# A change to a kernel

A Trainium2 kernel in raw Bass. Each change is traced through the code before it is run; then its result is given, and at the end why.

## The inputs

From the reference program:

~~~python
kernel_name = 'mk_gnn_ffn_d1_gnn_r8_b2bea6'
~~~

The reference program's inputs, by name, type and shape:

~~~text
x: float32 [1250, 512]
src: int32 [20000]
dst: int32 [20000]
edge_attr_64: float32 [20000, 64]
L0_gnn_W1: float32 [1088, 512]
L0_gnn_b1: float32 [512]
L0_gnn_W2: float32 [512, 512]
L0_gnn_b2: float32 [512]
L0_gnn_W3: float32 [1024, 512]
L0_gnn_b3: float32 [512]
L0_gnn_W4: float32 [512, 512]
L0_gnn_b4: float32 [512]
L0_gnn_gamma: float32 [512]
L0_gnn_beta: float32 [512]
L0_ffn_gate_weight: float32 [16, 512]
L0_ffn_w1: float32 [16, 256, 512]
L0_ffn_w2: float32 [16, 512, 256]
~~~

## The kernel

This version passes the check below. Parts that the changes do not touch are left out, as marked.

~~~python
from contextlib import ExitStack
import concourse.bass as bass
from concourse import mybir
F32 = mybir.dt.float32
F32R = mybir.dt.float32r
I32 = mybir.dt.int32
ALU = mybir.AluOpType
ACT = mybir.ActivationFunctionType
AX_X = mybir.AxisListType.X
NODES, HID, EDGES, EDIM = 1250, 512, 20000, 64
EXPERTS, FFN = 16, 256
P = 128
NB = 125
NE = NB + 1
BLOCKS = NODES // NB
# ... lines 16 to 22 stand in the diff
X_MAX = 20.75
EXP_LN_SET = "natural_log_exp_and_others"
NO_NODE = 1 << 20
TOP_K = 2
ROW_PARTS = (slice(0, 112), slice(112, NB))
# ... lines 28 to 33 stand in the diff
    def inc(self, ins):
        self.n += 1
        ins.then_inc(self.sem, 1)
    def wait(self):
        self.eng.wait_ge(self.sem, self.n)
    def step(self, ins):
        self.inc(ins)
        self.wait()
def f32(ap):
    return ap.bitcast(F32)
def need(eng, sem, n):
    if not isinstance(n, int) or n > 0:
        eng.wait_ge(sem, n)
def item(i, c, slots=2, unroll=None):
# ... lines 48 to 51 left out
def steps(eng, step, first, last, lo, hi, unroll=2):
    for s in range(first, lo):
        step(0, s)
    with eng.Fori(0, (hi - lo + 1) // unroll) as i:
        for a in range(unroll):
            step(i, lo + a)
    for s in range(hi + 1, last + 1):
        step(0, s)
def gnn_ffn_kernel(nc, x, src, dst, edge_attr, W1, b1, W2, b2, W3, b3, W4, b4, gamma, beta, gate_w, w1, w2, out):
    top = ExitStack()
    with top:
        def dram(name, shape, dt):
# ... lines 64 to 71 stand in the diff
            return ctx.enter_context(nc.sbuf_tensor(name, shape, dt))
        ident = sb("ident", [P, P], F32)
        ones = sb("ones", [P, P], F32)
# ... lines 75 to 79 left out
        agg = sb("agg", [NB, BLOCKS, HID], F32)
        tri = sb("tri", [NB, NB], F32)
        lg = sb("lg", [NB, BLOCKS, 2 * EXPERTS], F32)
        node_ctx = ExitStack()
        xn_all = sb("xn_all", [NB, BLOCKS, HID], F32, node_ctx)
        w_raw = sb("w_raw", [P, 2 * KC, HID], F32, node_ctx)
        w1h = w3h = sb("w1h_w3h", [P, 2 * KC, HID], F32R, node_ctx)
        w1l = w3l = sb("w1l_w3l", [P, 2 * KC, HID], F32R, node_ctx)
        edge_ctx = ExitStack()
        W2h = sb("W2h", [P, KC, HID], F32R, edge_ctx)
# ... lines 90 to 98 stand in the diff
        edge_ctx.close()
        x1_all = agg
# ... lines 101 to 103 left out
def prologue(nc, T):
    x, src, dst, edge_attr = T["x"], T["src"], T["dst"], T["edge_attr"]
    W1, W2 = T["W1"], T["W2"]
# ... lines 107 to 116 stand in the diff
            return ctx.enter_context(nc.sbuf_tensor(name, shape, dt))
        def pb(name, shape, dt=F32):
# ... lines 119 to 135 left out
        rs = sb("rs", [NB, 4, BLOCKS], F32)
# ... lines 137 to 164 stand in the diff
        ps_b = pb("ps_b", [P, 2, 512])
# ... lines 166 to 172 stand in the diff
        a_stored = [sem(f"a_stored{k}") for k in range(2)]
        b_stored = [sem(f"b_stored{k}") for k in range(2)]
# ... lines 175 to 180 stand in the diff
        def _(sp):
            x_rows = x.rearrange("(i p) d -> p i d", p=NB)
            for k in range(BLOCKS // 2):
                for rows in ROW_PARTS:
                    sp.dma_start(x_raw[rows, 2 * k:2 * k + 2, :], x_rows[rows, 2 * k:2 * k + 2, :]).then_inc(x_in[k], 16)
# ... lines 186 to 196 left out
            def step(i, c):
                t, k, _ = item(i, c - 1)
                if within(t, BLOCKS):
                    sp.wait_ge(S["a_out"], t + 1)
                    for rows in ROW_PARTS:
                        sp.dma_start(src_rows[bass.ds(t, 1), rows].rearrange("a p d -> (a p) d"), tabs[rows, k, 0, :]).then_inc(a_stored[k], 16)
                    sp.wait_ge(S["b_out"], t + 1)
                    for rows in ROW_PARTS:
                        sp.dma_start(dst_rows[bass.ds(t, 1), rows].rearrange("a p d -> (a p) d"), tabs[rows, k, 1, :]).then_inc(b_stored[k], 16)
# ... lines 206 to 210 left out
        def _(pool):
            nc.gpsimd.memset(next_i[:], NO_NODE).then_inc(S["next_set"], 1)
            c = Count(pool, S["pool_step"])
            c.inc(nc.gpsimd.memset(ident[:], 0.0))
            c.inc(nc.gpsimd.memset(ones[:], 1.0))
# ... lines 216 to 224 stand in the diff
            c.inc(nc.gpsimd.affine_select(out=tri[:], in_=tri[:], compare_op=ALU.is_gt, fill=0.0, base=0,
# ... lines 226 to 247 stand in the diff
                nc.gpsimd.memset(carrier[:], 0.0).then_inc(S["carried"], 1)
                with pool.If(unsorted > 0):
                    pool.wait_ge(S["pos_ready"], 1)
                    ea_cols = edge_attr.rearrange("(p j) d -> j p d", p=EP)
                    with pool.Fori(0, EJ) as j:
                        pool.dma_start(ea_row[:], ea_cols[bass.ds(j, 1)].rearrange("a p d -> (a p) d")).then_inc(S["scat_in"], 16)
                        nc.gpsimd.tensor_copy(rec_row[:], rec_i[:, bass.ds(j, 1), :].rearrange("p a r -> p (a r)")).then_inc(S["row_ready"], 1)
                        nc.gpsimd.tensor_copy(pos_row[:], pos_i[:, bass.ds(j, 1)]).then_inc(S["row_ready"], 1)
                        pool.wait_ge(S["row_ready"], j * 2 + 2)
                        pool.wait_ge(S["scat_in"], j * 16 + 16)
                        pool.wait_ge(S["carried"], j + 1)
                        nc.gpsimd.tensor_tensor(carrier[0:1, 0:1], carrier[0:1, 1:2], carrier[0:1, 1:2], ALU.add).then_inc(S["carried"], 1)
                        pool.indirect_dma_start(out=ea_scr[:, :], out_offset=bass.IndirectOffsetOnAxis(ap=pos_row[:, 0:1], axis=0),
# ... lines 261 to 270 stand in the diff
                    pool.wait_ge(S["xn_ready"], t + 1)
                    need(pool, S["xt_tr"], t - 1)
                    nc.gpsimd.tensor_copy(xn_op[0:NB, k, :], xn_all[:, bass.ds(t, 1), :].rearrange("p a d -> p (a d)")).then_inc(S["op_ready"], 1)
                if isinstance(i, int) and c == 3:
                    grouped()
# ... lines 276 to 279 left out
            nc.gpsimd.memset(agg[:], 0.0).then_inc(S["pool_step"], 1)
            c.n += 1
            unsorted = pool.value_load(flag_i[0:1, 0:1], min_val=0, max_val=EDGES)
# ... lines 283 to 290 stand in the diff
                act.dma_start(bias_raw[:, n, :], T[b].rearrange("(a n) -> a n", a=1).to_broadcast([2, HID])).then_inc(S["bias_in"], 16)
# ... lines 292 to 326 left out
        def _(dve):
# ... lines 328 to 353 left out
            def bias_rows(first, end, ready):
# ... lines 355 to 358 left out
                nc.vector.scalar_tensor_tensor(out=bias_r[0:2, first:end, :], in0=hi, scalar=row_is1[0:2, 0:1], in1=raw,
                                               op0=ALU.mult, op1=ALU.add).then_inc(S["bias_ready"], 1)
# ... lines 361 to 367 stand in the diff
                dve.wait_ge(S["next_in"], 32)
                c.step(nc.vector.tensor_tensor(below[:, BLOCKS + 1, :], next_i[:], dst_i[:], ALU.is_lt))
                nc.vector.tensor_reduce(out=row_cnt[:], in_=below[:], axis=AX_X, op=ALU.add).then_inc(S["cnt_ready"], 1)
            def first_edges():
                dve.wait_ge(S["cnt_sum"], 1)
# ... lines 373 to 403 stand in the diff
                    for b in range(BLOCKS + 1):
                        ins = nc.vector.tensor_tensor_scan(out=rank[:, b, :], data0=below[:, BLOCKS, :], data1=below[:, b, :],
                                                           initial=row_off[:, b:b + 1], op0=ALU.mult, op1=ALU.add)
                    ins.then_inc(S["rank_step"], 1)
                    dve.wait_ge(S["rank_step"], 1)
                    nc.vector.tensor_tensor(rank[:, 0:BLOCKS, :], rank[:, 1:BLOCKS + 1, :], rank[:, 0:BLOCKS, :], ALU.subtract).then_inc(S["rank_step"], 1)
                    nc.vector.tensor_tensor(below[:, 0:BLOCKS, :], below[:, 1:BLOCKS + 1, :], below[:, 0:BLOCKS, :], ALU.subtract).then_inc(S["rank_step"], 1)
# ... lines 411 to 415 left out
                    nc.vector.tensor_tensor(rank[:, 0:BLOCKS, :], rank[:, 0:BLOCKS, :], below[:, 0:BLOCKS, :], ALU.mult).then_inc(S["rank_step"], 1)
                    dve.wait_ge(S["rank_step"], 5)
                    nc.vector.tensor_reduce(out=pos_f[:], in_=rank[:, 0:BLOCKS, :].rearrange("p b j -> p j b"), axis=AX_X, op=ALU.add).then_inc(S["rank_step"], 1)
                    dve.wait_ge(S["rank_step"], 6)
                    nc.vector.tensor_copy(pos_i[:], pos_f[:]).then_inc(S["pos_ready"], 1)
            def step(i, c):
                t, k, _ = item(i, c)
                if within(t, BLOCKS):
                    dve.wait_ge(S["xT_hi"], t + 1)
                    nc.vector.tensor_tensor(xTl[:, k, :], ps_t[:, k, 0:KC * NE], f32(xTh[:, k, :]), ALU.subtract).then_inc(S["xT_lo"], 1)
                if isinstance(i, int) and c == 0:
                    bias_rows(0, 1, 1)
                    for w in range(KC, KC + KC // 2):
                        dve.wait_ge(S["w1_hi"], w + 1)
                        nc.vector.tensor_tensor(w1l[:, w, :], w1_raw[:, w, :], f32(w1h[:, w, :]), ALU.subtract).then_inc(S["w1_dst_lo"], 1)
                if isinstance(i, int) and c == 1:
# ... lines 432 to 440 stand in the diff
                    need(dve, b_stored[k], used * 32)
                    nc.vector.tensor_copy(tabs[:, k, 1, :], ps_b[0:NB, k, :]).then_inc(S["b_out"], 1)
                if isinstance(i, int) and c == 0:
# ... lines 444 to 454 stand in the diff
            def step(i, c):
# ... lines 456 to 463 left out
                if within(t, BLOCKS):
# ... lines 465 to 467 left out
                    for n, ps, ready, free in ((0, ps_a, "a_ready", "a_out"), (1, ps_b, "b_ready", "b_out")):
# ... lines 469 to 475 left out
                        for q in range(KC):
                            hi, lo = xTh[:, k, q * NE:(q + 1) * NE], xTl[:, k, q * NE:(q + 1) * NE]
# ... lines 478 to 481 left out
                if isinstance(i, int) and c == 2:
# ... lines 483 to 495 stand in the diff
    ctx, sems = ExitStack(), []
    with ctx:
        def sb(name, shape, dt=F32):
            return ctx.enter_context(nc.sbuf_tensor(name, shape, dt))
# ... lines 500 to 516 stand in the diff
        def slots(name, n):
# ... lines 518 to 537 stand in the diff
            for s in range(FIRST, LAST + 1):
                p = s + 5
                if exists(p):
                    k = p % IN
# ... lines 542 to 553 stand in the diff
        @block.gpsimd
        def _(pool):
            for s in range(FIRST, LAST + 1):
# ... lines 557 to 563 stand in the diff
                        pool.indirect_dma_start(out=gath[:, k, j, :], out_offset=None, in_=src_table[:, :],
                                                in_offset=bass.IndirectOffsetOnAxis(ap=idx_sl[:, p % IN, j, 0:1], axis=0)).then_inc(src_gath[k], 16)
                p = s + 1
                if exists(p):
                    k = p % GA
                    pool.wait_ge(*loaded(src_gath, GA, p, 32))
                    for j in range(2):
                        pool.indirect_dma_start(out=gath[:, k, j, :], out_offset=None, in_=dst_table[:, :],
                                                in_offset=bass.IndirectOffsetOnAxis(ap=idx_sl[:, p % IN, j, 1:2], axis=0),
                                                compute_op=ALU.add).then_inc(both_gath[k], 16)
# ... lines 574 to 583 stand in the diff
        def _(act):
            nc.scalar.preload_act_table_set(EXP_LN_SET)
            for s in range(FIRST, LAST + 1):
# ... lines 587 to 618 left out
                if exists(g):
                    act.wait_ge(S["ln2"], g + 1)
# ... lines 621 to 626 stand in the diff
            def add_sums(p, j):
                b = dve.value_load(block_i[0:1, p * 2 + j:p * 2 + j + 1], min_val=0, max_val=BLOCKS - 1)
                row = agg[:, bass.ds(b, 1), :].rearrange("p a d -> p (a d)")
                dve.wait_ge(S["sum_ps"], p + 1)
                if p * 2 + j > 0:
# ... lines 632 to 662 stand in the diff
                        dve.wait_ge(S["lin2_ps"], r - 1)
                    nc.vector.tensor_copy(hTh[:, r % 2], h).then_inc(S["h_hi"], 1)
                if exists(f):
                    dve.wait_ge(S["quot2"], f + 1)
                    nc.vector.scalar_tensor_tensor(out=a3, in0=a3, scalar=1.0, in1=ps_2[:, f % 2],
                                                   op0=ALU.subtract, op1=ALU.mult).then_inc(S["msg_ready"], 1)
# ... lines 669 to 675 stand in the diff
                    nc.vector.tensor_tensor(hTl[:, r % 2], h, f32(hTh[:, r % 2]), ALU.subtract).then_inc(S["h_lo"], 1)
                if exists(g):
# ... lines 678 to 688 stand in the diff
        def _(pe):
# ... lines 690 to 706 left out
            for s in range(FIRST, LAST + 1):
# ... lines 708 to 713 stand in the diff
                    gathered_bank(p, 0)
                    if p >= 5:
                        pe.wait_ge(S["summed"], (p - 4) * 2)
                    gathered_bank(p, 1).then_inc(S["gath_read"], 1)
# ... lines 718 to 720 left out
                if exists(p):
                    for d in range(KC):
                        nc.tensor.matmul(ps_1[:, p % 2, d, :], Wch[:, d * P:(d + 1) * P], eaT[:, p % 2, :], start=False, stop=False, skip_group_check=True)
                        ins = nc.tensor.matmul(ps_1[:, p % 2, d, :], Wcl[:, d * P:(d + 1) * P], eaT[:, p % 2, :], start=False, stop=True, skip_group_check=True)
# ... lines 725 to 739 stand in the diff
                        pe.wait_ge(S["msg_ready"], r - 1)
# ... lines 741 to 747 stand in the diff
                        pe.wait_ge(S["summed"], (n - 5) * 2 + 1)
                    for j in range(2):
                        ins = nc.tensor.transpose(ps_1[:, n % 2, 0, j * P:(j + 1) * P], ea_sl[:, n % IN, j, :], ident[:])
                    ins.then_inc(S["eaT_ps"], 1)
# ... lines 752 to 754 left out
def node_phase(nc, T):
    ident, minus_r, plus_r, bias_r = T["ident"], T["minus_r"], T["plus_r"], T["bias_r"]
    half_col, eps_col, agg, xn_all = T["half_col"], T["eps_col"], T["agg"], T["xn_all"]
    w_raw, w3h, w3l = T["w_raw"], T["w3h"], T["w3l"]
# ... lines 759 to 762 left out
    with ctx:
        def sb(name, shape, dt=F32):
            return ctx.enter_context(nc.sbuf_tensor(name, shape, dt))
# ... lines 766 to 796 left out
        S = {n: sem(n) for n in names}
# ... lines 798 to 802 left out
        FIRST, LAST, LO, HI = -1, BLOCKS + 4, 5, BLOCKS - 2
# ... lines 804 to 811 left out
            def step(i, c):
                z, kz, _ = item(i, c - 3)
                if within(z, BLOCKS):
                    sp.wait_ge(S["xl_ready"], z + 1)
                    for rows in ROW_PARTS:
                        sp.dma_start(xl_rows[bass.ds(z, 1), rows].rearrange("a p d -> (a p) d"), xl_op[rows, kz, :]).then_inc(xl_stored[kz], 16)
                t, k, _ = item(i, c + 1)
                if within(t, BLOCKS):
                    need(sp, S["x1_done"], t - 1)
                    for rows in ROW_PARTS:
                        sp.dma_start(x_sl[rows, k, :], x_rows[bass.ds(t, 1), rows].rearrange("a p d -> (a p) d")).then_inc(x_in[k], 16)
# ... lines 823 to 830 left out
            def step(i, c):
                t, k, _ = item(i, c + 1)
                if within(t, BLOCKS) and not first_tile(t):
                    need(pool, S["cat_ps"], t - 1)
                    nc.gpsimd.tensor_copy(cat_op[0:NB, k, 0:HID], xn_all[:, bass.ds(t, 1), :].rearrange("p a d -> p (a d)"))
                    nc.gpsimd.tensor_copy(cat_op[0:NB, k, HID:2 * HID], agg[:, bass.ds(t, 1), :].rearrange("p a d -> p (a d)")).then_inc(S["op_ready"], 1)
                p, kp, used = item(i, c - 1)
                if within(p, BLOCKS):
                    pool.wait_ge(S["gb_in"], 32)
                    pool.wait_ge(x_in[kp], used * 32 + 32)
                    nc.gpsimd.tensor_tensor(x_sl[:, kp, :], x_sl[:, kp, :], beta_b[0:NB, :], ALU.add).then_inc(S["xb_ready"], 1)
# ... lines 842 to 1059 left out
def ffn_phase(nc, T):
    ident, ones, tri, lg = T["ident"], T["ones"], T["tri"], T["lg"]
    x1_all, xl_scr, route_scr, out = T["x1_all"], T["xl_scr"], T["route_scr"], T["out"]
    E, FC, RT = EXPERTS, FFN // P, ROUTE_TILES
# ... lines 1064 to 1066 left out
    with ctx:
        def sb(name, shape, dt=F32):
            return ctx.enter_context(nc.sbuf_tensor(name, shape, dt))
# ... lines 1070 to 1089 left out
        cnt_i = sb("f_cnt_i", [P, E], I32)
# ... lines 1091 to 1093 left out
        base = sb("base", [NB, E])
# ... lines 1095 to 1122 left out
        ROWS = 2 * 32 + E
# ... lines 1124 to 1129 left out
        ps_m = pb("f_ps_m", [P, 512])
# ... lines 1131 to 1133 left out
        S = {n: sem(n) for n in names}
# ... lines 1135 to 1137 left out
        FIRST, LAST, LO, HI, UNROLL = -3, RT + 2, 4, RT - 4, 4
# ... lines 1139 to 1183 left out
            def step(i, c):
                g, k, _ = tile(i, c + 2)
                if within(g, RT):
                    pool.wait_ge(S["row_ready"], g + 1)
                    need(pool, S["xgT_ps"], g - 1)
                    pool.wait_ge(S["carried"], g + 1)
                    nc.gpsimd.tensor_tensor(carrier[:, 0:1], carrier[:, 1:2], carrier[:, 1:2], ALU.add).then_inc(S["carried"], 1)
                    pool.indirect_dma_start(out=xg[:, k, :], out_offset=None, in_=xl_scr[:, :],
                                            in_offset=bass.IndirectOffsetOnAxis(ap=row_sl[:, k, 0:1], axis=0)).then_inc(gathered[k], 16)
# ... lines 1193 to 1213 left out
            def step(i, c):
                n, kn, _ = tile(i, c + 1)
                if within(n, RT):
                    act.wait_ge(S["xgT_ps"], n + 1)
                    need(act, S["h_ps"], n - 1)
                    nc.scalar.activation(xgTh[:, kn, :], ps_t[:, kn, :], ACT.Copy).then_inc(S["xgT_hi"], 1)
                t, k, _ = tile(i, c)
                if within(t, RT):
                    act.wait_ge(S["h_ps"], t + 1)
                    need(act, S["sum_ps"], t - 1)
                    nc.scalar.activation(hs[:, k, :], ps_n[:, k, 0:FFN], ACT.Silu).then_inc(S["h_act"], 1)
# ... lines 1225 to 1286 left out
            nc.vector.tensor_copy(flat(pos_i[:]), flat(pos_f[:])).then_inc(S["pos_ready"], 1)
# ... lines 1288 to 1319 left out
                    nc.vector.tensor_copy(row_sl[:, k, :], row_i[:, bass.ds(g, 1)]).then_inc(S["row_ready"], 1)
# ... lines 1321 to 1445 left out
    for i, (shape, dtype) in enumerate(_OUTS):
# ... lines 1447 to 1451 left out
~~~

## The check

Each version is built for the chip and then run in the instruction-level simulator with its race detector on. The run must end, and the outputs must be finite and agree with the reference within bounds. A version can fail by a data race, a semaphore race, a deadlock, NaN or inf, wrong values, a read of memory that it has not written, or a refusal by the build. The simulator fills memory that was never written with NaN and refuses most reads of bytes that still belong to an earlier tile. The race detector takes semaphore waits and drains, with what follows from them, as order. Queue order serves between TensorE's matmuls and transposes, except in the row-tile case below; on another engine it does not order a compute instruction's write after an earlier compute instruction's read, whatever the distance. It also counts as data races, when nothing orders them, two engines on one PSUM bank and 32-partition quadrant, reads included; two matmuls from different row tiles of one tiling mode into one bank and quadrant; and two Pool instructions in which different Q7 cores both read or both write the same 16 partitions, the cores being counted from each operand's start partition. A wait on an engine's compute instruction covers its earlier compute instructions. Most reads of SBUF or PSUM bytes last written under another tensor's name are refused, padding included.

## Change 1, to the kernel above

~~~diff
--- before.py
+++ after.py
@@ -16,7 +16,11 @@
 KC = HID // P
 EP = 125
 EJ = EDGES // EP
-TILES = (EDGES + BLOCKS * (P - 1)) // P
+TILES = 2 * ((EDGES + 2 * P - 1) // (2 * P))
+ROWS = TILES * P
+VISITS = TILES + BLOCKS - 2
+VISITS += VISITS % 2
+RING = 14
 PAIRS = TILES // 2
 EPS = 1e-5
 EXP_MAX = float(2 ** 30)
@@ -28,6 +32,7 @@
 ROUTE_TILES = (TOP_K * NODES + EXPERTS * (P - 1)) // P
 assert EP == NB
 assert TILES % 2 == 0 and PAIRS % 2 == 1
+assert VISITS >= (EDGES + P - 1) // P + BLOCKS - 1 and RING >= BLOCKS - 1 + 4
 class Count:
     def __init__(self, eng, sem):
         self.eng, self.sem, self.n = eng, sem, 0
@@ -64,8 +69,9 @@
             return nc.dram_tensor(name, shape, dt).ap()
         src_table = dram("src_table", (NODES, HID), F32)
         dst_table = dram("dst_table", (NODES, HID), F32)
-        ea_scr = dram("ea_scr", (EDGES + P, EDIM), F32)
-        idx_scr = dram("idx_scr", (EDGES + P, 3), I32)
+        ea_scr = dram("ea_scr", (ROWS, EDIM), F32)
+        idx_scr = dram("idx_scr", (ROWS, 2), I32)
+        dst_scr = dram("dst_scr", (TILES, P), I32)
         xl_scr = dram("xl_scr", (NODES, HID), F32)
         route_scr = dram("route_scr", (ROUTE_TILES * P, 1), I32)
         def sb(name, shape, dt, ctx=top):
@@ -90,9 +96,9 @@
         W2l = sb("W2l", [P, KC, HID], F32R, edge_ctx)
         Wch = sb("Wch", [P, HID], F32R, edge_ctx)
         Wcl = sb("Wcl", [P, HID], F32R, edge_ctx)
-        start_i = sb("start_i", [P, TILES], I32, edge_ctx)
-        block_i = sb("block_i", [P, TILES], I32, edge_ctx)
-        block_off = sb("block_off", [P, TILES], F32, edge_ctx)
+        slot_i = sb("slot_i", [P, VISITS], I32, edge_ctx)
+        block_i = sb("block_i", [P, VISITS], I32, edge_ctx)
+        dloc = sb("dloc", [P, VISITS], F32, edge_ctx)
         iota_n = sb("iota_n", [P, NE], F32, edge_ctx)
         prologue(nc, locals())
         edge_phase(nc, locals())
@@ -107,10 +113,10 @@
     ident, ones, minus_r, plus_r, bias_r = T["ident"], T["ones"], T["minus_r"], T["plus_r"], T["bias_r"]
     eps_col, half_col, agg, tri = T["eps_col"], T["half_col"], T["agg"], T["tri"]
     W2h, W2l, Wch, Wcl = T["W2h"], T["W2l"], T["Wch"], T["Wcl"]
-    start_i, block_i, block_off, iota_n = T["start_i"], T["block_i"], T["block_off"], T["iota_n"]
+    slot_i, block_i, dloc, iota_n = T["slot_i"], T["block_i"], T["dloc"], T["iota_n"]
     w1_raw, w1h, w1l = T["w_raw"], T["w1h"], T["w1l"]
     xn_all, src_table, dst_table = T["xn_all"], T["src_table"], T["dst_table"]
-    ea_scr, idx_scr = T["ea_scr"], T["idx_scr"]
+    ea_scr, idx_scr, dst_scr = T["ea_scr"], T["idx_scr"], T["dst_scr"]
     ctx, sems = ExitStack(), []
     with ctx:
         def sb(name, shape, dt):
@@ -137,28 +143,38 @@
         dst_i = sb("dst_i", [EP, EJ], I32)
         src_i = sb("src_i", [EP, EJ], I32)
         next_i = sb("next_i", [EP, EJ], I32)
-        rec_i = sb("rec_i", [EP, EJ, 3], I32)
-        tail_i = sb("tail_i", [P, 3], I32)
-        tail_ea = sb("tail_ea", [P, EDIM], F32)
+        TAIL = ROWS - EDGES
+        rec_i = sb("rec_i", [EP, EJ, 2], I32)
+        tail_i = sb("tail_i", [TAIL // 2, 2, 2], I32)
+        tail_dst = sb("tail_dst", [TAIL // 2, 2], I32)
+        tail_ea = sb("tail_ea", [TAIL // 2, 2 * EDIM], F32)
         below = sb("below", [EP, BLOCKS + 2, EJ], F32)
         row_cnt = sb("row_cnt", [EP, BLOCKS + 2], F32)
         first = sb("first", [P, BLOCKS + 2], F32)
         row_off = sb("row_off", [EP, BLOCKS + 2], F32)
         cnt_i = sb("cnt_i", [P, BLOCKS], I32)
-        nt = sb("nt", [P, BLOCKS], F32)
-        tbase = sb("tbase", [P, BLOCKS + 1], F32)
-        off = sb("off", [P, BLOCKS + 1], F32)
-        doff = sb("doff", [P, BLOCKS], F32)
-        iota_t = sb("iota_t", [P, TILES], F32)
-        reached = sb("reached", [P, BLOCKS, TILES], F32)
-        start_f = sb("start_f", [P, TILES], F32)
-        block_f = sb("block_f", [P, TILES], F32)
+        tfirst = sb("tfirst", [P, BLOCKS], F32)
+        shared = sb("shared", [P, BLOCKS], F32)
+        extra = sb("extra", [P, BLOCKS], F32)
+        vbase = sb("vbase", [P, BLOCKS], F32)
+        iota_v = sb("iota_v", [P, VISITS], F32)
+        iota_s = sb("iota_s", [P, -(-VISITS // RING) * RING], F32)
+        reached = sb("reached", [P, BLOCKS - 1, VISITS], F32)
+        behind = sb("behind", [P, VISITS], F32)
+        tile_f = sb("tile_f", [P, VISITS], F32)
+        slot_f = sb("slot_f", [P, VISITS], F32)
+        wrap_f = sb("wrap_f", [P, VISITS], F32)
+        block_f = sb("block_f", [P, VISITS], F32)
+        block_off = sb("block_off", [P, VISITS], F32)
+        tile_col = sb("tile_col", [P, 2], I32)
+        vdst_i = sb("vdst_i", [P, 2, P], I32)
+        vdst_f = sb("vdst_f", [P, 2, P], F32)
         flag_i = sb("flag_i", [1, 1], I32)
         pos_f = sb("pos_f", [EP, EJ], F32)
         pos_i = sb("pos_i", [EP, EJ], I32)
         carrier = sb("carrier", [1, 2], F32)
         ea_row = sb("ea_row", [EP, EDIM], F32)
-        rec_row = sb("rec_row", [EP, 3], I32)
+        rec_row = sb("rec_row", [EP, 2], I32)
         pos_row = sb("pos_row", [EP, 1], I32)
         ps_t = pb("ps_t", [P, 2, 512])
         ps_a = pb("ps_a", [P, 2, 512])
@@ -166,7 +182,8 @@
         ps_m = pb("ps_m", [P, 512])
         names = ("w2_in wc_in bias_in dst_in src_in next_in rec_out tail_out ea_out next_set const pool_step dve_step "
                  "w1_hi w1_lo w1_dst_lo edge_hi bias_hi_ready bias_ready cnt_ready cnt_sum var_ready rstd_ready xn_ready op_ready "
-                 "xt_tr xT_hi xT_lo a_ready b_ready a_out b_out meta_ready rank_step pos_ready scat_in scat_out row_ready carried").split()
+                 "xt_tr xT_hi xT_lo a_ready b_ready a_out b_out meta_ready rank_step pos_ready scat_in scat_out row_ready carried "
+                 "dst_out tiles_set col_ps col_ready vdst_in vdst_ready vdst_ps").split()
         S = {n: sem(n) for n in names}
         x_in = [sem(f"x_in{k}") for k in range(BLOCKS // 2)]
         w1_in = [sem(f"w1_in{k}") for k in range(2)]
@@ -175,6 +192,8 @@
         block = ctx.enter_context(nc.Block())
         src_rows = src_table.rearrange("(i p) d -> i p d", p=NB)
         dst_rows = dst_table.rearrange("(i p) d -> i p d", p=NB)
+        dst_flat = dst_scr.rearrange("t p -> (t p)")
+        VISIT_PARTS = (P, VISITS - P)
         def first_tiles(t):
             return isinstance(t, int) and t < 2
         @block.sync
@@ -216,9 +235,11 @@
             c.inc(nc.gpsimd.memset(tri[:], 1.0))
             c.inc(nc.gpsimd.memset(row_is1[:], 0.0))
             c.inc(nc.gpsimd.memset(tail_i[:], 0))
+            c.inc(nc.gpsimd.memset(tail_dst[:], NO_NODE))
             c.inc(nc.gpsimd.memset(tail_ea[:], 0.0))
             c.inc(nc.gpsimd.memset(f32(bias_r[:, 1, :]), 0.0))
-            c.step(nc.gpsimd.iota(iota_t[:], [[1, TILES]], base=0, channel_multiplier=0, allow_small_or_imprecise_dtypes=True))
+            c.inc(nc.gpsimd.iota(iota_s[:], [[0, iota_s.shape[1] // RING], [1, RING]], base=0, channel_multiplier=0, allow_small_or_imprecise_dtypes=True))
+            c.step(nc.gpsimd.iota(iota_v[:], [[1, VISITS]], base=0, channel_multiplier=0, allow_small_or_imprecise_dtypes=True))
             c.inc(nc.gpsimd.iota(iota_n[:], [[1, NE]], base=0, channel_multiplier=0, allow_small_or_imprecise_dtypes=True))
             c.inc(nc.gpsimd.affine_select(out=ident[:], in_=ident[:], compare_op=ALU.not_equal, fill=1.0, base=0,
                                           pattern=[[-1, P]], channel_multiplier=1))
@@ -226,22 +247,21 @@
                                           pattern=[[1, EP]], channel_multiplier=-1))
             c.inc(nc.gpsimd.affine_select(out=row_is1[:], in_=row_is1[:], compare_op=ALU.not_equal, fill=1.0, base=0,
                                           pattern=[[-1, 2]], channel_multiplier=1))
-            c.inc(nc.gpsimd.memset(tail_i[:, 2:3], NO_NODE))
             c.inc(nc.gpsimd.memset(eps_col[:], EPS))
             c.step(nc.gpsimd.memset(half_col[:], 0.5))
             nc.gpsimd.memset(xn_op[:], 0.0).then_inc(S["const"], 1)
             for k in range(KC + KC // 2, 2 * KC):
                 pool.wait_ge(S["w1_hi"], k + 1)
                 nc.gpsimd.tensor_tensor(w1l[:, k, :], w1_raw[:, k, :], f32(w1h[:, k, :]), ALU.subtract).then_inc(S["w1_dst_lo"], 1)
-            pool.dma_start(idx_scr[EDGES:EDGES + P, :], tail_i[:]).then_inc(S["tail_out"], 16)
-            pool.dma_start(ea_scr[EDGES:EDGES + P, :], tail_ea[:]).then_inc(S["tail_out"], 16)
+            pool.dma_start(idx_scr[EDGES:ROWS, :].rearrange("(p j) r -> p (j r)", j=2), tail_i[:].rearrange("p j r -> p (j r)")).then_inc(S["tail_out"], 16)
+            pool.dma_start(dst_flat[EDGES:ROWS].rearrange("(p j) -> p j", j=2), tail_dst[:]).then_inc(S["tail_out"], 16)
+            pool.dma_start(ea_scr[EDGES:ROWS, :].rearrange("(p j) d -> p (j d)", j=2), tail_ea[:]).then_inc(S["tail_out"], 16)
             pool.wait_ge(S["const"], 1)
             def grouped():
                 pool.wait_ge(S["dst_in"], 16)
                 pool.wait_ge(S["src_in"], 16)
                 c.inc(nc.gpsimd.tensor_copy(rec_i[:, :, 0], src_i[:]))
                 c.inc(nc.gpsimd.tensor_copy(rec_i[:, :, 1], dst_i[:]))
-                c.inc(nc.gpsimd.tensor_copy(rec_i[:, :, 2], dst_i[:]))
                 c.wait()
                 pool.wait_ge(S["meta_ready"], 1)
                 unsorted = pool.value_load(flag_i[0:1, 0:1], min_val=0, max_val=EDGES)
@@ -261,10 +281,13 @@
                                                 in_=ea_row[:], in_offset=None).then_inc(S["scat_out"], 16)
                         pool.indirect_dma_start(out=idx_scr[:, :], out_offset=bass.IndirectOffsetOnAxis(ap=pos_row[:, 0:1], axis=0),
                                                 in_=rec_row[:], in_offset=None).then_inc(S["scat_out"], 16)
-                        pool.wait_ge(S["scat_out"], j * 32 + 32)
+                        pool.indirect_dma_start(out=dst_flat.rearrange("(n a) -> n a", a=1), out_offset=bass.IndirectOffsetOnAxis(ap=pos_row[:, 0:1], axis=0),
+                                                in_=rec_row[:, 1:2], in_offset=None).then_inc(S["scat_out"], 16)
+                        pool.wait_ge(S["scat_out"], j * 48 + 48)
                 with pool.Else():
                     pool.dma_start(ea_scr[0:EDGES, :].rearrange("(p j) d -> p (j d)", p=P - 3), edge_attr.rearrange("(p j) d -> p (j d)", p=P - 3)).then_inc(S["ea_out"], 16)
                     pool.dma_start(idx_scr[0:EDGES, :].rearrange("(p j) r -> p (j r)", p=EP), rec_i[:].rearrange("p j r -> p (j r)")).then_inc(S["rec_out"], 16)
+                    pool.dma_start(dst_flat[0:EDGES].rearrange("(p j) -> p j", p=EP), dst_i[:]).then_inc(S["dst_out"], 16)
             def step(i, c):
                 t, k, _ = item(i, c)
                 if within(t, BLOCKS) and not first_tiles(t):
@@ -283,8 +306,13 @@
             with pool.If(unsorted < 1):
                 pool.wait_ge(S["ea_out"], 16)
                 pool.wait_ge(S["rec_out"], 16)
-            pool.wait_ge(S["tail_out"], 32)
+                pool.wait_ge(S["dst_out"], 16)
+            pool.wait_ge(S["tail_out"], 48)
             c.wait()
+            pool.wait_ge(S["col_ready"], 1)
+            for n, rows in enumerate(VISIT_PARTS):
+                pool.indirect_dma_start(out=vdst_i[0:rows, n, :], out_offset=None, in_=dst_scr[:, :],
+                                        in_offset=bass.IndirectOffsetOnAxis(ap=tile_col[0:rows, n:n + 1], axis=0)).then_inc(S["vdst_in"], 16)
         @block.scalar
         def _(act):
             for n, b in enumerate(("b1", "b2", "b3", "b4")):
@@ -361,7 +389,6 @@
             def edges_below():
                 c.inc(nc.vector.memset(below[:, 0, :], 0.0))
                 c.inc(nc.vector.memset(below[:, BLOCKS, :], 1.0))
-                c.inc(nc.vector.memset(tbase[:, 0:1], 0.0))
                 dve.wait_ge(S["dst_in"], 16)
                 for b in range(1, BLOCKS):
                     c.inc(nc.vector.tensor_scalar(below[:, b, :], dst_i[:], float(NB * b), None, ALU.is_lt))
@@ -373,31 +400,45 @@
                 c.inc(nc.vector.tensor_copy(first[:], ps_m[:, 0:BLOCKS + 2]))
                 c.step(nc.vector.tensor_copy(row_off[:], ps_m[0:EP, 64:64 + BLOCKS + 2]))
                 nc.vector.tensor_copy(flag_i[:], first[0:1, BLOCKS + 1:BLOCKS + 2]).then_inc(S["meta_ready"], 1)
-                c.step(nc.vector.scalar_tensor_tensor(out=cnt_i[:], in0=first[:, 1:BLOCKS + 1], scalar=float(P - 1), in1=first[:, 0:BLOCKS],
-                                                      op0=ALU.add, op1=ALU.subtract))
+                c.step(nc.vector.tensor_copy(cnt_i[:], first[:, 0:BLOCKS]))
                 c.step(nc.vector.tensor_scalar(cnt_i[:], cnt_i[:], 7, None, ALU.arith_shift_right))
-                c.step(nc.vector.tensor_copy(nt[:], cnt_i[:]))
-                c.step(nc.vector.tensor_tensor_scan(out=tbase[:, 1:BLOCKS + 1], data0=ones[:, 0:BLOCKS], data1=nt[:], initial=0.0,
+                c.step(nc.vector.tensor_copy(tfirst[:], cnt_i[:]))
+                c.step(nc.vector.scalar_tensor_tensor(out=shared[:], in0=tfirst[:], scalar=float(P), in1=first[:, 0:BLOCKS],
+                                                      op0=ALU.mult, op1=ALU.is_lt))
+                c.step(nc.vector.tensor_tensor_scan(out=extra[:], data0=ones[:, 0:BLOCKS], data1=shared[:], initial=0.0,
                                                     op0=ALU.mult, op1=ALU.add))
-                c.step(nc.vector.scalar_tensor_tensor(out=off[:], in0=tbase[:], scalar=-float(P), in1=first[:, 0:BLOCKS + 1],
-                                                      op0=ALU.mult, op1=ALU.add))
-                c.inc(nc.vector.tensor_tensor(doff[:], off[:, 1:BLOCKS + 1], off[:, 0:BLOCKS], ALU.subtract))
-            def tiles_reached():
-                for b in range(BLOCKS):
-                    c.inc(nc.vector.tensor_scalar(reached[:, b, :], iota_t[:], tbase[:, b + 1:b + 2], None, ALU.is_ge))
+                c.step(nc.vector.tensor_tensor(vbase[:], tfirst[:], extra[:], ALU.add))
+            def visits_reached():
+                for b in range(1, BLOCKS):
+                    c.inc(nc.vector.tensor_scalar(reached[:, b - 1, :], iota_v[:], vbase[:, b:b + 1], None, ALU.is_ge))
                 c.wait()
-            def tile_blocks():
-                c.step(nc.vector.tensor_reduce(out=block_f[:], in_=reached[:, 0:BLOCKS - 1, :].rearrange("p b t -> p t b"), axis=AX_X, op=ALU.add))
-                for b in range(BLOCKS):
-                    c.inc(nc.vector.tensor_scalar(reached[:, b, :], reached[:, b, :], doff[:, b:b + 1], None, ALU.mult))
+            def visit_blocks():
+                c.step(nc.vector.tensor_reduce(out=block_f[:], in_=reached[:].rearrange("p b v -> p v b"), axis=AX_X, op=ALU.add))
+                for b in range(1, BLOCKS):
+                    c.inc(nc.vector.tensor_scalar(reached[:, b - 1, :], reached[:, b - 1, :], shared[:, b:b + 1], None, ALU.mult))
                 c.wait()
-            def tile_starts():
-                c.step(nc.vector.tensor_reduce(out=start_f[:], in_=reached[:].rearrange("p b t -> p t b"), axis=AX_X, op=ALU.add))
-                c.step(nc.vector.scalar_tensor_tensor(out=start_f[:], in0=iota_t[:], scalar=float(P), in1=start_f[:], op0=ALU.mult, op1=ALU.add))
-                c.inc(nc.vector.tensor_scalar(start_i[:], start_f[:], float(EDGES), None, ALU.min))
+            def visit_tiles():
+                c.step(nc.vector.tensor_reduce(out=behind[:], in_=reached[:].rearrange("p b v -> p v b"), axis=AX_X, op=ALU.add))
+                c.inc(nc.vector.tensor_tensor(tile_f[:], iota_v[:], behind[:], ALU.subtract))
+                c.inc(nc.vector.tensor_tensor(slot_f[:], iota_s[:, 0:VISITS], behind[:], ALU.subtract))
                 c.inc(nc.vector.tensor_copy(block_i[:], block_f[:]))
                 c.inc(nc.vector.tensor_scalar(block_off[:], block_f[:], float(NB), None, ALU.mult))
                 c.wait()
+                nc.vector.tensor_scalar(tile_f[:], tile_f[:], float(TILES - 1), None, ALU.min).then_inc(S["tiles_set"], 1)
+                c.step(nc.vector.tensor_scalar(wrap_f[:], slot_f[:], 0.0, float(RING), ALU.is_lt, ALU.mult))
+                c.step(nc.vector.tensor_tensor(slot_i[:], slot_f[:], wrap_f[:], ALU.add))
+            def visit_columns():
+                dve.wait_ge(S["col_ps"], 1)
+                for n, rows in enumerate(VISIT_PARTS):
+                    ins = nc.vector.tensor_copy(tile_col[0:rows, n:n + 1], ps_m[0:rows, 128 + n:129 + n])
+                ins.then_inc(S["col_ready"], 1)
+            def visit_nodes():
+                dve.wait_ge(S["vdst_in"], 32)
+                for n, rows in enumerate(VISIT_PARTS):
+                    ins = nc.vector.tensor_copy(vdst_f[0:rows, n, :], vdst_i[0:rows, n, :])
+                ins.then_inc(S["vdst_ready"], 1)
+                dve.wait_ge(S["vdst_ps"], 1)
+                c.step(nc.vector.tensor_tensor(dloc[:], ps_m[:, 256:256 + VISITS], block_off[:], ALU.subtract))
             def places():
                 unsorted = dve.value_load(flag_i[0:1, 0:1], min_val=0, max_val=EDGES)
                 with dve.If(unsorted > 0):
@@ -432,9 +473,10 @@
                     normalised(4, BLOCKS)
                     edges_below()
                 if isinstance(i, int) and c == BLOCKS - 2:
-                    tile_starts()
+                    visit_tiles()
                 if isinstance(i, int) and c == BLOCKS - 1:
                     bias_rows(1, 4, 2)
+                    visit_columns()
                 t, k, used = item(i, c - 1)
                 if within(t, BLOCKS):
                     dve.wait_ge(S["b_ready"], t + 1)
@@ -444,11 +486,12 @@
                     normalised(2, 4)
                 if isinstance(i, int) and c == 2:
                     first_edges()
-                    tiles_reached()
+                    visits_reached()
                 if isinstance(i, int) and c == 3:
-                    tile_blocks()
+                    visit_blocks()
                     places()
             steps(dve, step, 0, BLOCKS, 4, BLOCKS - 3)
+            visit_nodes()
         @block.tensor
         def _(pe):
             pe.wait_ge(S["const"], 1)
@@ -483,13 +526,22 @@
                     pe.wait_ge(S["cnt_ready"], 1)
                     nc.tensor.matmul(ps_m[:, 0:BLOCKS + 2], ones[0:EP, :], row_cnt[:], start=True, stop=True)
                     nc.tensor.matmul(ps_m[0:EP, 64:64 + BLOCKS + 2], tri[:], row_cnt[:], start=True, stop=True).then_inc(S["cnt_sum"], 1)
-            steps(pe, step, 0, BLOCKS, 4, BLOCKS - 1)
+            steps(pe, step, 0, BLOCKS - 1, 4, BLOCKS - 2)
+            pe.wait_ge(S["tiles_set"], 1)
+            for n, rows in enumerate(VISIT_PARTS):
+                ins = nc.tensor.transpose(ps_m[0:rows, 128 + n:129 + n], tile_f[0:1, n * P:n * P + rows], ident[0:1, 0:1])
+            ins.then_inc(S["col_ps"], 1)
+            step(0, BLOCKS)
+            pe.wait_ge(S["vdst_ready"], 1)
+            for n, rows in enumerate(VISIT_PARTS):
+                ins = nc.tensor.transpose(ps_m[:, 256 + n * P:256 + n * P + rows], vdst_f[0:rows, n, :], ident[0:rows, 0:rows])
+            ins.then_inc(S["vdst_ps"], 1)
     nc.clear_and_free_semaphores(sems)
     nc.all_engine_barrier()
 def edge_phase(nc, T):
     W2h, W2l, Wch, Wcl = T["W2h"], T["W2l"], T["Wch"], T["Wcl"]
     ident, minus_r, bias_r, half_col, iota_n = T["ident"], T["minus_r"], T["bias_r"], T["half_col"], T["iota_n"]
-    start_i, block_i, block_off, agg = T["start_i"], T["block_i"], T["block_off"], T["agg"]
+    slot_i, block_i, dloc, agg = T["slot_i"], T["block_i"], T["dloc"], T["agg"]
     w_raw, w3h, w3l = T["w_raw"], T["w3h"], T["w3l"]
     src_table, dst_table, ea_scr, idx_scr = T["src_table"], T["dst_table"], T["ea_scr"], T["idx_scr"]
     IN, GA, A2, E2 = 4, 3, 3, 2 * P
@@ -500,17 +552,16 @@
         def sem(name):
             sems.append(nc.alloc_semaphore(name))
             return sems[-1]
-        idx_sl = sb("idx_sl", [P, IN, 2, 3], I32)
+        idx_sl = sb("idx_sl", [P, IN, 2, 2], I32)
         ea_sl = sb("ea_sl", [P, IN, 2, 2 * EDIM])
         eaT = sb("eaT", [2 * EDIM, 2, E2], F32R)
         gath = sb("gath", [P, GA, 2, HID])
-        act1 = sb("act1", [P, 2, KC, E2])
         act2 = sb("act2", [P, A2, 2, HID])
-        hTh = sb("hTh", [P, 2, KC, E2], F32R)
-        hTl = sb("hTl", [P, 2, KC, E2], F32R)
-        msg_hi = sb("msg_hi", [P, 2, 2, HID], F32R)
-        msg_lo = sb("msg_lo", [P, 2, 2, HID], F32R)
-        dloc = sb("dloc", [P, TILES])
+        msg_hi = sb("msg_hi", [P, RING, HID], F32R)
+        msg_lo = sb("msg_lo", [P, RING, HID], F32R)
+        def half_of(w, first):
+            return w[:, first:first + KC, :].rearrange("p a n -> p (a n)").rearrange("p (s d e) -> p s d e", s=2, d=KC)
+        hTh, hTl, act1 = half_of(w3l, 0), half_of(w3l, KC), f32(half_of(w3h, KC))
         onehot = sb("onehot", [P, 2, 2, NE], F32R)
         ps_1 = ctx.enter_context(nc.psum_tensor("ps_1", [P, 2, KC, E2], F32))
         ps_2 = ctx.enter_context(nc.psum_tensor("ps_2", [P, 2, 2, HID], F32))
@@ -518,20 +569,27 @@
             return [sem(f"{name}{k}") for k in range(n)]
         idx_in, ea_in = slots("idx_in", IN), slots("ea_in", IN)
         src_gath, both_gath = slots("src_gath", GA), slots("both_gath", GA)
-        names = ("dst_ready eaT_ps eaT_hi eaT_lo gath_read lin1_ps exp1 inc1 sq1 ln1 quot1 h_ready h_hi h_lo lin2_ps "
+        names = ("eaT_ps eaT_hi eaT_lo gath_read lin1_ps exp1 inc1 sq1 ln1 quot1 h_ready h_hi h_lo lin2_ps "
                  "exp2 inc2 sq2 ln2 quot2 msg_ready msg_hi_ready msg_lo0_ready msg_lo1_ready onehot_ready sum_ps summed w3_in w3_hi w3_lo").split()
         S = {n: sem("e_" + n) for n in names}
         block = ctx.enter_context(nc.Block())
-        FIRST, LAST = -5, PAIRS + 4
+        SUMS = VISITS // 2
+        FIRST, LAST = -5, SUMS + 4
         def exists(p):
             return 0 <= p < PAIRS
+        def visited(m):
+            return 0 <= m < SUMS
+        def ring(p):
+            return slice(2 * p % RING, 2 * p % RING + 2)
+        def ring_free(p):
+            return p - 1 if 2 * p >= RING else 0
         def loaded(sem_of_slot, n, p, per_pair):
             return sem_of_slot[p % n], (p // n + 1) * per_pair
         def sums(p):
             return ps_1[:, (p + 1) % 2].rearrange("p d e -> p (d e)").rearrange("p (j n) -> p j n", j=2)
-        act_parts = {PAIRS: (7, 0, 1, 2), PAIRS + 1: (3, 4, 5, 6)}
-        dve_parts = {PAIRS + 1: (0, 1), PAIRS + 2: (2,), PAIRS + 3: (3, 4, 5, 6)}
-        pool_parts = {PAIRS + 1: (7,)}
+        act_parts = {PAIRS: (0, 1, 2, 3), PAIRS + 1: (4, 5, 6, 7)}
+        dve_parts = {PAIRS + 2: (0, 1), PAIRS + 3: (2, 3), PAIRS + 4: (4, 5)}
+        pool_parts = {PAIRS + 3: (7, 6)}
         hi_order = act_parts[PAIRS] + act_parts[PAIRS + 1]
         @block.sync
         def _(sp):
@@ -542,12 +600,10 @@
                     if p >= IN:
                         sp.wait_ge(*loaded(both_gath, GA, p - IN, 32))
                         sp.wait_ge(S["eaT_ps"], p - IN + 1)
-                        sp.wait_ge(S["dst_ready"], p - IN + 1)
-                    for j in range(2):
-                        first = sp.value_load(start_i[0:1, p * 2 + j:p * 2 + j + 1], min_val=0, max_val=EDGES)
-                        sp.dma_start(idx_sl[:, k, j, :], idx_scr[bass.ds(first, P), :]).then_inc(idx_in[k], 16)
-                        for half in range(2):
-                            sp.dma_start(ea_sl[:, k, j, half * EDIM:(half + 1) * EDIM], ea_scr[bass.ds(first, P), :]).then_inc(ea_in[k], 16)
+                    edges = slice(p * E2, (p + 1) * E2)
+                    sp.dma_start(idx_sl[:, k], idx_scr[edges, :].rearrange("(j p) r -> p j r", p=P)).then_inc(idx_in[k], 16)
+                    for half in range(2):
+                        sp.dma_start(ea_sl[:, k, :, half * EDIM:(half + 1) * EDIM], ea_scr[edges, :].rearrange("(j p) d -> p j d", p=P)).then_inc(ea_in[k], 16)
                 if s == PAIRS - 3:
                     sp.wait_ge(*loaded(both_gath, GA, PAIRS - 1, 32))
                     sp.dma_start(w_raw[:], T["W3"].rearrange("(k p) n -> p k n", p=P)).then_inc(S["w3_in"], 16)
@@ -557,7 +613,7 @@
                 p = s + 2
                 if exists(p):
                     k = p % GA
-                    pool.wait_ge(*loaded(idx_in, IN, p, 32))
+                    pool.wait_ge(*loaded(idx_in, IN, p, 16))
                     if p >= GA:
                         pool.wait_ge(S["gath_read"], p - GA + 1)
                     for j in range(2):
@@ -574,10 +630,10 @@
                 p = s - 4
                 if exists(p):
                     pool.wait_ge(S["msg_hi_ready"], p + 1)
-                    if p >= 2:
-                        pool.wait_ge(S["sum_ps"], p - 1)
-                    nc.gpsimd.tensor_tensor(msg_lo[:, p % 2, 1], act2[:, p % A2, 1], f32(msg_hi[:, p % 2, 1]), ALU.subtract).then_inc(S["msg_lo1_ready"], 1)
+                    need(pool, S["sum_ps"], ring_free(p))
+                    nc.gpsimd.tensor_tensor(msg_lo[:, ring(p)][:, 1], act2[:, p % A2, 1], f32(msg_hi[:, ring(p)][:, 1]), ALU.subtract).then_inc(S["msg_lo1_ready"], 1)
                 for w in pool_parts.get(s, ()):
+                    pool.wait_ge(S["lin2_ps"], PAIRS)
                     pool.wait_ge(S["w3_hi"], hi_order.index(w) + 1)
                     nc.gpsimd.tensor_tensor(w3l[:, w, :], w_raw[:, w, :], f32(w3h[:, w, :]), ALU.subtract).then_inc(S["w3_lo"], 1)
         @block.scalar
@@ -621,6 +677,8 @@
                     nc.scalar.activation(a2, a2, ACT.Exp, scale=-1.0).then_inc(S["quot2"], 1)
                 for w in act_parts.get(s, ()):
                     act.wait_ge(S["w3_in"], 16)
+                    if w >= KC:
+                        act.wait_ge(S["h_lo"], PAIRS)
                     nc.scalar.activation(w3h[:, w, :], w_raw[:, w, :], ACT.Copy).then_inc(S["w3_hi"], 1)
         @block.vector
         def _(dve):
@@ -632,31 +690,26 @@
                     dve.wait_ge(S["summed"], p * 2 + j)
                 nc.vector.tensor_tensor(row, row, sums(p)[0:NB, j, :], ALU.add).then_inc(S["summed"], 1)
             for s in range(FIRST, LAST + 1):
-                p, r, g, f, m, o, l = s, s - 1, s - 2, s - 3, s - 4, s - 5, s + 2
+                p, r, g, f, m, o = s, s - 1, s - 2, s - 3, s - 4, s - 5
                 a1, h, a2, a3, a4 = act1[:, p % 2], act1[:, r % 2], act2[:, g % A2], act2[:, f % A2], act2[:, m % A2]
                 if exists(p):
                     dve.wait_ge(S["eaT_hi"], p + 1)
                     nc.vector.tensor_tensor(eaT[EDIM:, p % 2, :], ps_1[EDIM:, p % 2, 0, :], f32(eaT[EDIM:, p % 2, :]), ALU.subtract).then_inc(S["eaT_lo"], 1)
-                if exists(o):
+                if visited(o):
                     add_sums(o, 1)
                 if exists(r):
                     dve.wait_ge(S["quot1"], r + 1)
                     nc.vector.scalar_tensor_tensor(out=h, in0=h, scalar=1.0, in1=ps_1[:, r % 2],
                                                    op0=ALU.subtract, op1=ALU.mult).then_inc(S["h_ready"], 1)
-                if exists(l):
-                    dve.wait_ge(*loaded(idx_in, IN, l, 32))
-                    nc.vector.tensor_tensor(dloc[:, 2 * l:2 * l + 2], idx_sl[:, l % IN, :, 2], block_off[:, 2 * l:2 * l + 2], ALU.subtract).then_inc(S["dst_ready"], 1)
-                if exists(m):
-                    dve.wait_ge(S["dst_ready"], m + 1)
+                if visited(m):
                     if m >= 2:
                         dve.wait_ge(S["sum_ps"], m - 1)
                     nc.vector.tensor_tensor(onehot[:, m % 2], iota_n[:].unsqueeze(1).to_broadcast([P, 2, NE]),
                                             dloc[:, 2 * m:2 * m + 2].unsqueeze(2).to_broadcast([P, 2, NE]), ALU.is_equal).then_inc(S["onehot_ready"], 1)
                 if exists(m):
                     dve.wait_ge(S["msg_hi_ready"], m + 1)
-                    if m >= 2:
-                        dve.wait_ge(S["sum_ps"], m - 1)
-                    nc.vector.tensor_tensor(msg_lo[:, m % 2, 0], a4[:, 0], f32(msg_hi[:, m % 2, 0]), ALU.subtract).then_inc(S["msg_lo0_ready"], 1)
+                    need(dve, S["sum_ps"], ring_free(m))
+                    nc.vector.tensor_tensor(msg_lo[:, ring(m)][:, 0], a4[:, 0], f32(msg_hi[:, ring(m)][:, 0]), ALU.subtract).then_inc(S["msg_lo0_ready"], 1)
                 if exists(r):
                     dve.wait_ge(S["h_ready"], r + 1)
                     if r >= 2:
@@ -669,7 +722,7 @@
                 if exists(p):
                     dve.wait_ge(S["exp1"], p + 1)
                     nc.vector.tensor_scalar(a1, a1, EXP_MAX, 1.0, ALU.min, ALU.add).then_inc(S["inc1"], 1)
-                if exists(m):
+                if visited(m):
                     add_sums(m, 0)
                 if exists(r):
                     dve.wait_ge(S["h_hi"], r + 1)
@@ -678,11 +731,11 @@
                     dve.wait_ge(S["exp2"], g + 1)
                     nc.vector.tensor_scalar(a2, a2, EXP_MAX, 1.0, ALU.min, ALU.add).then_inc(S["inc2"], 1)
                 if exists(f):
-                    if f >= 2:
-                        dve.wait_ge(S["sum_ps"], f - 1)
+                    need(dve, S["sum_ps"], ring_free(f))
                     dve.wait_ge(S["msg_ready"], f + 1)
-                    nc.vector.tensor_copy(msg_hi[:, f % 2], a3).then_inc(S["msg_hi_ready"], 1)
+                    nc.vector.tensor_copy(msg_hi[:, ring(f)], a3).then_inc(S["msg_hi_ready"], 1)
                 for w in dve_parts.get(s, ()):
+                    dve.wait_ge(S["lin2_ps"], PAIRS)
                     dve.wait_ge(S["w3_hi"], hi_order.index(w) + 1)
                     nc.vector.tensor_tensor(w3l[:, w, :], w_raw[:, w, :], f32(w3h[:, w, :]), ALU.subtract).then_inc(S["w3_lo"], 1)
         @block.tensor
@@ -708,6 +761,8 @@
                 p, n, r, g, m = s, s + 1, s - 1, s - 2, s - 4
                 if exists(g):
                     hi_tile(g, 0)
+                if visited(m):
+                    slots = [pe.value_load(slot_i[0:1, 2 * m + j:2 * m + j + 1], min_val=0, max_val=RING - 1) for j in range(2)]
                 if exists(p):
                     pe.wait_ge(*loaded(both_gath, GA, p, 32))
                     pe.wait_ge(S["eaT_lo"], p + 1)
@@ -725,15 +780,16 @@
                     ins.then_inc(S["lin1_ps"], 1)
                 if exists(g):
                     lo_tile(g, 1).then_inc(S["lin2_ps"], 1)
-                if exists(m):
+                if visited(m):
                     pe.wait_ge(S["onehot_ready"], m + 1)
-                    pe.wait_ge(S["msg_lo0_ready"], m + 1)
-                    pe.wait_ge(S["msg_lo1_ready"], m + 1)
+                    pe.wait_ge(S["msg_lo0_ready"], min(m + 1, PAIRS))
+                    pe.wait_ge(S["msg_lo1_ready"], min(m + 1, PAIRS))
                     pe.wait_ge(S["h_ready"], min(m + 4, PAIRS))
                     o = sums(m)
                     for j in range(2):
-                        nc.tensor.matmul(o[0:NE, j, :], onehot[:, m % 2, j, :], msg_hi[:, m % 2, j, :], start=True, stop=False)
-                        ins = nc.tensor.matmul(o[0:NE, j, :], onehot[:, m % 2, j, :], msg_lo[:, m % 2, j, :], start=False, stop=True)
+                        for n, part in enumerate((msg_hi, msg_lo)):
+                            ins = nc.tensor.matmul(o[0:NE, j, :], onehot[:, m % 2, j, :], part[:, bass.ds(slots[j], 1), :].rearrange("p a n -> p (a n)"),
+                                                   start=n == 0, stop=n == 1)
                     ins.then_inc(S["sum_ps"], 1)
                 if exists(r):
                     if r >= 2:
@@ -741,7 +797,7 @@
                     pe.wait_ge(S["h_hi"], r + 1)
                     hi_tile(r, 1)
                 if exists(n):
-                    pe.wait_ge(*loaded(ea_in, IN, n, 64))
+                    pe.wait_ge(*loaded(ea_in, IN, n, 32))
                     if n >= 2:
                         pe.wait_ge(S["h_ready"], n - 1)
                     if n >= 5:
~~~

### Trace

1. The hunks in order.
 - Constants: TILES = 2*((20000+255)//256) = 158, ROWS = 20224, VISITS = 158+8 = 166, RING = 14, PAIRS = 79.
 - DRAM: `ea_scr` and `idx_scr` take ROWS rows, `idx_scr` two columns; `dst_scr` [158,128] is new.
 - Shared SBUF: `slot_i`, `block_i`, `dloc` of 166 columns; `start_i` goes.
 - Prologue buffers: tails [112,..], `tfirst`, `shared`, `extra`, `vbase`, `iota_v`, `iota_s`, `behind`, `tile_col`, `vdst_*`. New semaphores run from `dst_out` to `vdst_ps`.
 - Pool: iotas, tail DMAs, a third scatter, two gathers of `dst_scr` rows.
 - DVE: visit tables replace tile tables; `visit_nodes` follows the loop.
 - PE prologue: `steps(pe, step, 0, BLOCKS - 1, 4, BLOCKS - 2)`, transposes into `ps_m`, then `step(0, BLOCKS)`.
 - Edge phase: SUMS = 83, message ring of 14, hTh/hTl/act1 laid in w3l/w3h, slots read by `pe.value_load`, merged loads with thresholds 16 and 32, later W3 parts.

2. Do the visit tables cover every edge? `tfirst` is floor(first/128), `shared` is 1 for an unaligned block start, and `vbase = tfirst + extra`. At v = vbase[b] the tile is vbase[b] - extra[b] = tfirst[b], so a shared tile is visited once more for the new block. The most visits are 157 + 9 = 166, equal to VISITS. For an extra visit `tile_f` is clamped to 157, rows 20096 to 20223, all NO_NODE from `tail_dst`. `(v mod 14) - behind` lies in -9..13, and `wrap_f` adds 14 below zero. The arithmetic is right.

3. Can a ring slot be overwritten early? Pair f overwrites tiles 2f-14 and 2f-13. The last visit that may read tile 2f-13 is 2f-13+9 = 2f-4, in visit pair f-2. `need(dve, S["sum_ps"], ring_free(f))` waits f-1, meaning sums 0..f-2 are done. For f = 7 that is 6, sums 0..5, and the last reader is visit 10 in pair 5. That wait closes the ring.

4. DRAM tails: 224 rows are 112 x 2, and `tail_out` gets three DMAs, so 48 is the full count. The sorted branch waits `dst_out` 16; the unsorted one waits 48 per trip. Each then precedes the gathers into `vdst_i`, which wait `col_ready`.

5. The PE prologue loop. BLOCKS = 1250/125 = 10. Which steps does the new call run? The helper reads `for s in range(first, lo)`, `with eng.Fori(0, (hi - lo + 1) // unroll) as i`, `step(i, lo + a)`, then `for s in range(hi + 1, last + 1)`.
 - Before: first 0, last 10, lo 4, hi 9. Steps 0..3, then 6//2 = 3 trips for 4..9, then 10. All eleven run.
 - After: first 0, last 9, lo 4, hi 8. Steps 0..3, then 5//2 = 2 trips, (4,5) and (6,7), then range(9, 10) gives 9. The added `step(0, BLOCKS)` gives 10.
 Step 8 is never emitted. An odd span of five with unroll 2 loses its last member.

6. Does anything else emit it? The DVE call `steps(dve, step, 0, BLOCKS, 4, BLOCKS - 3)` has hi = 7: 4 steps, 2 trips, then 8, 9, 10, complete. On PE nothing between the loop and `step(0, BLOCKS)` performs it: only the `tiles_set` wait and two transposes.

7. What depends on step 8? The transposes and the matmuls for `ps_a` and `ps_b` are inside PE's `step`; their exact index lines are left out. Each is guarded by `within(t, BLOCKS)`, so over steps 0..10 ten tiles are transposed and ten projected. One step missing in the middle leaves each chain with nine completions, whichever tile offset the step uses for it. DVE asks for the tenth: `dve.wait_ge(S["b_ready"], t + 1)` at t = 9 needs 10, and so does `dve.wait_ge(S["xT_hi"], t + 1)`. SP also waits `a_out` and `b_out` up to 10.

8. Does it get that far, or does a race come first? The plausible layout is transpose t = c and projection t = c-1. PE step 9 then raises the transpose count to 9, which lets the consumers of t = 8 go ahead on the stale slot 0. DVE step 8 waits `b_ready` 8, met by step 9's projection; it reads ps_b slot 1, which has no writer then. These are stale reads, ordered. DVE step 9 then waits `xT_hi` 10, which follows from a tenth transpose that never comes. DVE never reaches `visit_columns`, so `col_ready` is never raised, and Pool stops before its gathers. PE's `step(0, BLOCKS)` lacks its tenth operand too. No engine can release another, so the prologue's block does not end.

9. Other places, briefly. In the edge phase PE sets `p, n, r, g, m = s, s + 1, ...` and the new `for n, part in enumerate((msg_hi, msg_lo))` rebinds n to 1. The later `if exists(n)` block then transposes pair 1 at every step from s = 4 whose m is visited. At s = 4, n should be 5, which waits `summed` >= 1; with n = 1 the test for n >= 5 fails, and the transpose writes ps_1[:, 1, 0], the bank of `sums(0)` column j = 0, while DVE's `add_sums(0, 0)` may read it. ea_sl slot 1 is also being refilled for pair 5 while the wait asks only 32. That is a data race, but in a phase entered only after the prologue's `all_engine_barrier`.

10. The aliases hold: hTh and hTl lie in w3l, and W3 parts wait `lin2_ps` PAIRS; act1 lies in w3h[KC:], and parts w >= KC wait `h_lo` PAIRS. The `ps_m` ranges 128..129 and 256..421 fit one bank, and the DVE reads before the transposes are covered by `tiles_set` and `vdst_ready`.

11. Weighing. Two faults stand: the dropped PE step 8 in the prologue, certain on every schedule, and the rebound n in the edge phase, which would be a data race. The prologue is met first, and its missing tenth count leaves DVE, PE, SP and Pool waiting, so the forecast is a hang before the edge phase starts. The residual doubt is the hidden body of PE's step.

Verdict before the run: it deadlocks (chance of passing: 2 in 100).

### Result

The version was refused by the build.

~~~text
AssertionError: ran out of SBUF while allocating tensor msg_lo (dt.float32r[128, 14, 512]); need 28672B, have 28160B (base=201184, top=229344)
  line 1505, in kernel: gnn_ffn_kernel(nc, *args)
  line 104, in gnn_ffn_kernel: edge_phase(nc, locals())
  line 561, in edge_phase: msg_lo = sb("msg_lo", [P, RING, HID], F32R)
  line 551, in sb: return ctx.enter_context(nc.sbuf_tensor(name, shape, dt))
~~~

## Trying a fix

`msg_lo` needs 14 * 512 * 4 = 28672 bytes per partition; 229344 - 201184 leaves 28160, 512 too few. `onehot`, allocated next, needs another 2016, so the edge phase is 2528 short. The change set this off with `[P, RING, HID]`: the two rings take 57344 bytes, while the removed and aliased buffers return less. `RING` must stay even and at least 13. A repair must supply 2528 bytes without shrinking the ring. `w_raw` is float32 and idle until the W3 load, so the 4096 bytes of `ea_sl` fit there; that load must then await all `eaT_ps` transposes. Steps 5 and 9 already found two later faults, the skipped PE step 8 and the rebound `n`; both are mended here.

~~~diff
--- before.py
+++ after.py
@@ -527,5 +527,5 @@
                     nc.tensor.matmul(ps_m[:, 0:BLOCKS + 2], ones[0:EP, :], row_cnt[:], start=True, stop=True)
                     nc.tensor.matmul(ps_m[0:EP, 64:64 + BLOCKS + 2], tri[:], row_cnt[:], start=True, stop=True).then_inc(S["cnt_sum"], 1)
-            steps(pe, step, 0, BLOCKS - 1, 4, BLOCKS - 2)
+            steps(pe, step, 0, BLOCKS - 1, 4, BLOCKS - 1)
             pe.wait_ge(S["tiles_set"], 1)
             for n, rows in enumerate(VISIT_PARTS):
@@ -554,5 +554,5 @@
             return sems[-1]
         idx_sl = sb("idx_sl", [P, IN, 2, 2], I32)
-        ea_sl = sb("ea_sl", [P, IN, 2, 2 * EDIM])
+        ea_sl = w_raw[:, 0:2, :].rearrange("p a n -> p (a n)").rearrange("p (k j d) -> p k j d", k=IN, j=2)
         eaT = sb("eaT", [2 * EDIM, 2, E2], F32R)
         gath = sb("gath", [P, GA, 2, HID])
@@ -607,4 +607,5 @@
                 if s == PAIRS - 3:
                     sp.wait_ge(*loaded(both_gath, GA, PAIRS - 1, 32))
+                    sp.wait_ge(S["eaT_ps"], PAIRS)
                     sp.dma_start(w_raw[:], T["W3"].rearrange("(k p) n -> p k n", p=P)).then_inc(S["w3_in"], 16)
         @block.gpsimd
@@ -788,7 +789,7 @@
                     o = sums(m)
                     for j in range(2):
-                        for n, part in enumerate((msg_hi, msg_lo)):
+                        for half, part in enumerate((msg_hi, msg_lo)):
                             ins = nc.tensor.matmul(o[0:NE, j, :], onehot[:, m % 2, j, :], part[:, bass.ds(slots[j], 1), :].rearrange("p a n -> p (a n)"),
-                                                   start=n == 0, stop=n == 1)
+                                                   start=half == 0, stop=half == 1)
                     ins.then_inc(S["sum_ps"], 1)
                 if exists(r):
~~~

With `ea_sl` in `w_raw`, 32256 bytes stand before `msg_lo` and 1568 remain after `onehot`. The last transpose is issued at PE step `PAIRS - 2`, before any W3 part is needed, so the added wait closes no cycle. PE runs prologue steps 0 to 9, then 10, and the pair number `n` survives the sums. Left-out lines and the run-time slot in a matmul operand remain the risk. Chance of passing: 77 in 100.

The patched version was refused by the build.

~~~text
DOES NOT COMPILE: [INTERNAL_ERROR] [NCC_INLA001] Unhandled exception with message: === BIR verification failed ===
Reason: Instruction output is consumed by FP32r matmult I-680 but is not rounded to FP32r
Instruction: I-2745
Opcode: Activation
Instruction Source: (Activation: I-2745)Source Kernel "kernel:"File "kernel.py",line 650
Output index: 0
Argument AP:
Access Pattern: [[4096,128],[1,1024]]
Offset: 2048
Memory Location: {w1h_w3h}@SB<0,85952>(128x16384)#Internal DebugInfo: <w1h_w3h||[128, 8, 512]>
~~~

### A second try, on top of the first

The run shows the first fault gone: every tensor now fits, and a second fault of the change, hidden by it, shows. The message names an Activation writing 1024 elements per partition at offset 2048 of `w1h_w3h`. Offset 2048 is 4 * 512, row `KC`, and 1024 is `KC * E2`: the first slot of `act1`, which the change laid there as `f32(half_of(w3h, KC))`. Matmult I-680 takes operands from that same tensor as FP32r, so each write into it must be rounded, and an `act1` write as float32 is not. `hTh` and `hTl` are written as float32r and may stay. A repair must give `act1` float32 space: rows 4 to 7 of `w_raw`, beside `ea_sl` in rows 0 and 1. The W3 load must then also follow the last read of `act1`, counted by `h_lo`.

~~~diff
--- before.py
+++ after.py
@@ -562,5 +562,5 @@
         def half_of(w, first):
             return w[:, first:first + KC, :].rearrange("p a n -> p (a n)").rearrange("p (s d e) -> p s d e", s=2, d=KC)
-        hTh, hTl, act1 = half_of(w3l, 0), half_of(w3l, KC), f32(half_of(w3h, KC))
+        hTh, hTl, act1 = half_of(w3l, 0), half_of(w3l, KC), half_of(w_raw, KC)
         onehot = sb("onehot", [P, 2, 2, NE], F32R)
         ps_1 = ctx.enter_context(nc.psum_tensor("ps_1", [P, 2, KC, E2], F32))
@@ -608,4 +608,5 @@
                     sp.wait_ge(*loaded(both_gath, GA, PAIRS - 1, 32))
                     sp.wait_ge(S["eaT_ps"], PAIRS)
+                    sp.wait_ge(S["h_lo"], PAIRS)
                     sp.dma_start(w_raw[:], T["W3"].rearrange("(k p) n -> p k n", p=P)).then_inc(S["w3_in"], 16)
         @block.gpsimd
~~~

No float32 view of a float32r tensor is written by the aliases any more, and no space is added. `h_lo` reaches `PAIRS` at DVE step 79, while ACT waits `w3_in` at the end of its step 79; its last `quot1` likely stands before that, so no cycle closes. The simulator has not yet run this version, so a race or deadlock in the visit scheme could still appear. Chance of passing: 74 in 100.

The patched version passed the check.

The check passed, so the space, the rounding and the new waits hold there; the patched version was not run on a chip. It cures both refusals and keeps the ring. The prologue bound and the renaming were not tested alone. The W3 load now starts only after the last `h_lo`, where change 1 let it start after the last gather. The `h_lo` wait makes ACT's own `h_lo` wait for `w >= KC` superfluous, and the `eaT_ps` wait too if ACT's left-out lines make `eaT_hi` from `eaT_ps`. The second try's "each write into it must be rounded" goes further than the message, which reports one Activation; the kernel's zero memset through `f32(bias_r[:, 1, :])` is accepted.

## Why change 1 failed

Two rules of the build decide the case. All SBUF tensors live at one time must fit below the allocator's top, beside the reserved descriptor space; this gave the refusal of change 1. An Activation that writes into a tensor that an FP32r matmul reads must round its output to FP32r, and an alias made as a view of that tensor, as `act1` was of `w3h`, falls under its rule; this gave the refusal of the first patch.

Before the change each message buffer held four rows of 512, 8192 B, and `act1` was a float32 tensor of its own. The change adds 40960 B for the rings. It takes back 24576 B by the three aliases, 32 B from `idx_sl` and one 664-B table, a net growth of 15688 B.

On a chip. The build refuses this version, so no program exists and nothing reaches a chip.

The trace in hindsight. No step added up the space. Step 1 noted a "message ring of 14", step 3 checked only its reuse, and step 10 let the aliases that pay for it hold by order alone, without asking in which dtype `act1` is written there. Its "The aliases hold" is false for `act1`, as the second refusal shows.

The printed shapes gave the shortage. The visible allocations live at `msg_lo` come to 175348 B. `bias_r`, four rows of 512 by `bias_rows(1, 4, 2)`, adds 8192 B, and the Trainium skill, under "SBUF — State Buffer", reserves 16384 B for DMA descriptors: 199924 B. With `msg_lo` and `onehot` that is 230612 B, above 229376 B (224 KiB), before `minus_r` and `plus_r`.

Step 11 therefore ranked wrongly: a refusal by the build precedes any hang. The faults of steps 5 to 8 (PE step 8 never emitted) and step 9 (`n` rebound) were never run; the patched version has neither. Step 8's account of stale reads rests on an assumed layout.

To carry over. When a change deepens a message buffer into a ring and pays for it with aliases, add up bytes per partition for everything live at the last allocation of each phase, the reserved descriptor space included, and compare each alias's dtype with its host's, before tracing order.
